# A change to a kernel

A Trainium2 kernel in raw Bass. Each change is traced through the code before it is run; then its result is given, and at the end why.

## The kernel

This version passes the check below. Parts that the changes do not touch are left out, as marked.

~~~python
from contextlib import ExitStack
import numpy as np
import concourse.bass as bass
from concourse import mybir
ALU = mybir.AluOpType
ACT = mybir.ActivationFunctionType
AX = mybir.AxisListType.X
F32 = mybir.dt.float32
BF16 = mybir.dt.bfloat16
U32 = mybir.dt.uint32
T = 64
D = 256
KT = D // 128
SK = 6272
TILE = 128
NT = SK // TILE
SUB = 4
CHUNK = SUB * TILE
TWO = 2 * TILE
NC = -(-NT // SUB)
X3_PAIRS = NC // 2
SCORED = 12
PARTS = NT // SCORED
PROB_GROUPS = PARTS
LAST_IN = 2
X1_TILES = tuple(SCORED + (b == LAST_IN) for b in range(PARTS))
X1_FROM = tuple(TILE * sum(X1_TILES[:b]) for b in range(PARTS))
NH = 16
HD = 16
PAIRS = NH // 2
FD = 64
GROUPS = 8
GD = 128
NQ = 2 * GROUPS
# ... lines 35 to 40 left out
MAGIC = 12582912.0
# ... lines 42 to 47 stand in the diff
    return TILE * subs(c)
def span(c):
    return slice(CHUNK * c, CHUNK * c + width(c))
# ... lines 51 to 100 left out
def pack_piece(name, a):
    tr = lambda n: k_major(np.ascontiguousarray(a[n].T))
    cat = lambda *p: np.concatenate(p, 1)
    last = int(name[-1]) if name[-1].isdigit() else 0
    half = lambda n, i: k_major(np.ascontiguousarray(a[n][1024 * i:1024 * (i + 1)].T))
# ... lines 106 to 168 left out
    if name.startswith("f3_up"):
        _, first, end = F3_UP[last]
# ... lines 171 to 175 left out
    _, first, end = F3_DOWN[last]
# ... lines 177 to 262 left out
def perceiver(nc, io, first=0, last=11):
# ... lines 264 to 270 left out
    piece_from, at = {}, 0
    for s, n, w in PIECES:
        piece_from[n] = at
        at += w
    with ExitStack() as stack:
# ... lines 276 to 278 left out
        shared = {
# ... lines 280 to 309 left out
# ... lines 310 to 315 stand in the diff
        }
        shared_by = {name: by for by, signals in shared.items() for name, _, _ in signals}
        def sem(name):
            name = shared_by.get(name, name)
            if name not in sems:
                sems[name] = stack.enter_context(nc.semaphore(name))
            return sems[name]
        def since(name, n):
            for other, s, times in shared[shared_by[name]]:
                if other == name:
                    return n
                if runs(s):
                    n = n + times
# ... lines 329 to 332 left out
        ring = sb("ring", [128, NSLOT, SLOT])
# ... lines 334 to 344 left out
        S = sb("S", [128, SK])
# ... lines 346 to 349 left out
        x2_keys = sb("x2_keys", [128, 2, CHUNK])
        x2_probsT = sb("x2_probsT", [TILE, 2, 512])
        x2_q = sb("x2_q", [128, 128])
        ps = stack.enter_context(nc.psum_tensor("ps", [128, 8, 512], F32))
        psf = ps[:, :, :].rearrange("p b n -> p (b n)")
        def bank(b, n=512, p=128):
            return ps[0:p, b, 0:n]
# ... lines 357 to 365 left out
        def scratch(a, n, p=128):
            return S[0:p, a:a + n]
        def cut(ap, *dims):
            if len(dims) == 2:
                return ap.rearrange("p (a b) -> p a b", a=dims[0])
            return ap.rearrange("p (a b c) -> p a b c", a=dims[0], b=dims[1])
        def spread(ap, axis, n):
            shape = list(ap.shape)
            return ap.unsqueeze(axis).broadcast_to(shape[:axis] + [n] + shape[axis:])
# ... lines 375 to 381 left out
        def weights_here(eng, name):
            n = piece_no[name]
            if n in late:
                eng.wait_ge(sem("weights_late"), 16 * (late.index(n) + 1))
                return
            eng.wait_ge(sem(f"weights_in{n % NSLOT}"), 16 * (n // NSLOT + 1))
        weights_used = sem("weights_used")
        steps = {"dve": 0, "act": 0, "pool": 0}
        def link(eng, name, ins):
            steps[name] += 1
            ins.then_inc(sem(name + "_step"), 1)
            eng.wait_ge(sem(name + "_step"), steps[name])
        def busy(pe, n, b):
            product = C("ident").bitcast(BF16)
            moving = consts[:, 0:256].bitcast(BF16)
            for _ in range(n):
                pe.matmul(ps[:, b, :], product[:, 0:128], moving, start=True, stop=True)
        norms = [n for s in range(12) if runs(s) for n in {6: [6.5], 8: [8.5, 8]}.get(s, [s])]
# ... lines 400 to 405 stand in the diff
        def norm_scale(dve, n, out):
            dve.wait_ge(sem("rstd_ready"), norm_no[n] + 1)
            dve.tensor_scalar(out[:, :], x[:, :], moments[:, 0:1], rstd[:, 0:1], ALU.subtract, ALU.mult).then_inc(sem("norm_ready"), 1)
# ... lines 409 to 414 left out
        def norm_centred_vector(dve, n, meanwhile=None):
            norm_moments(dve)
            dve.tensor_scalar(xn[:, :], x[:, :], moments[:, 0:1], None, ALU.subtract).then_inc(sem("norm_ready"), 1)
# ... lines 418 to 425 left out
        def norm_pool(pool, n):
# ... lines 427 to 430 left out
# ... lines 431 to 442 stand in the diff
                ins = pe.transpose(ps[:, 7, k * T:(k + 1) * T], src[:, k * 128:(k + 1) * 128], C("ident")[0:T, 0:T])
            ins.then_inc(sem("normT_psum"), 1)
        def norm_scalar(act, n):
            act.wait_ge(sem("normT_psum"), transposed_no[n] + 1)
            act.copy(xnT[:, :, 0, :], cut(bank(7, KT * T), KT, T)).then_inc(sem("normT_ready"), 1)
        def normT_here(eng, n):
            eng.wait_ge(sem("normT_ready"), transposed_no[n] + 1)
# ... lines 450 to 452 left out
            pool.tensor_tensor(x[:, :], x[:, :], R(name), ALU.add).then_inc(sem("x_biased"), 1)
        def residual_vector(dve, s, product, ready):
            dve.wait_ge(*ready)
            if s in biased:
                dve.wait_ge(sem("x_biased"), biased.index(s) + 1)
            link(dve, "dve", dve.tensor_tensor(x[:, :], x[:, :], product, ALU.add))
# ... lines 459 to 465 stand in the diff
                ins = pe.transpose(ps[:, 7, n * T:(n + 1) * T], src[:, n * 128:(n + 1) * 128], C("ident")[0:T, 0:T])
            ins.then_inc(sem("attendedT_psum"), 1)
            project_out(pe, s, w, piece)
        def project_out(pe, s, w, piece=None):
            k = outs.index(s)
# ... lines 471 to 519 left out
        def mha_tensor(pe, s, n, meanwhile=None):
# ... lines 521 to 543 left out
            if masked:
                for c in range(2):
# ... lines 546 to 552 stand in the diff
                ins.then_inc(sem("mha_qkT_psum"), 1)
                busy(pe, BUSY_MHA[s][1], 4)
            for c in range(2):
                pe.wait_ge(sem("mha_keys_ready"), 2 * u + c + 1)
                for half in range(2):
                    part = keys[:, half, mha_part(g, c), :].rearrange("p h t -> p (h t)")
                    ins = pe.matmul(ps[rows_of(half), m_scores_bank[c], 0:g // 2 * T], m_qT[:, half, :], part, start=not masked, stop=True,
                                    skip_group_check=True)
                ins.then_inc(sem("mha_scores_psum"), 1)
# ... lines 562 to 568 stand in the diff
                    a = g // 2 * c + 2 * j
# ... lines 570 to 581 left out
            pe.wait_ge(sem("attended"), outs.index(s) + 1)
            pe.transpose(ps[:, 7, 0:128], m_attended, C("ident")).then_inc(sem("attendedT_psum"), 1)
            (project_dims if s == 8 else project_out)(pe, s, w[:, 1536:2048], MHA[s]["piece"])
        def mha_vector(dve, s):
# ... lines 586 to 626 left out
            else:
# ... lines 628 to 632 left out
                if m["rope"]:
                    link(dve, "dve", ins)
                    table, half = C(m["rope"][0]), m["rope"][1]
# ... lines 636 to 679 left out
        def self_attention(s, bias):
# ... lines 681 to 683 left out
            def dve_(dve):
# ... lines 685 to 695 left out
                residual_vector(dve, s, bank(6, D, T), (sem("projected"), outs.index(s) + 1))
# ... lines 697 to 705 stand in the diff
                mha_pool(pool, s)
# ... lines 707 to 738 left out
        def f0_tensor(pe):
# ... lines 740 to 762 left out
            busy(pe, 2, 4)
            pe.wait_ge(sem("f0_hT"), since("f0_hT", 1))
# ... lines 765 to 770 stand in the diff
        def silu_vector(dve, act, g, u, done):
            link(dve, "dve", dve.scalar_tensor_tensor(act, act, 1.0, g, ALU.add, ALU.mult))
            dve.scalar_tensor_tensor(act, act, 0.5, u, ALU.mult, ALU.mult).then_inc(done, 1)
        def f0_vector(dve):
            norm_vector(dve, 2)
            quantise(dve, 5, 6, 7)
            for part, (hidden, g, u) in enumerate(f0_parts):
# ... lines 778 to 784 left out
            dve.tensor_scalar(f0_exp, f0_l, f0_max, None, ALU.subtract).then_inc(sem("f0_shifted"), 1)
# ... lines 786 to 788 left out
            link(dve, "dve", dve.tensor_reduce(f0_sum, f0_exp, AX, ALU.add))
            link(dve, "dve", dve.reciprocal(f0_sum, f0_sum))
            link(dve, "dve", dve.tensor_scalar(f0_exp, f0_exp, f0_sum, None, ALU.mult))
            link(dve, "dve", dve.tensor_reduce(f0_weight, f0_exp, AX, ALU.add))
            dve.wait_ge(sem("f0_out_psum"), since("f0_out_psum", 1))
            for c in range(2):
                link(dve, "dve", dve.tensor_tensor(x[:, :], x[:, :], ps[rows_of(c), 6, 0:D], ALU.add))
# ... lines 796 to 801 stand in the diff
# ... lines 802 to 805 left out
            act.copy(f0_h, cut(bank(2), 4, 2 * T)).then_inc(sem("f0_hT"), 1)
            act.copy(f0_small_h, ps[:, 3, 0:T]).then_inc(sem("f0_small_hT"), 1)
# ... lines 808 to 828 left out
        def f1_tensor(pe):
# ... lines 830 to 879 left out
# ... lines 880 to 885 stand in the diff
                turn(n)
# ... lines 887 to 892 left out
        def f1_vector(dve):
# ... lines 894 to 920 left out
            if runs(6):
                dve.wait_ge(sem("x2_first_in"), 16)
# ... lines 923 to 929 left out
# ... lines 930 to 935 stand in the diff
# ... lines 936 to 940 left out
            def copy(n):
                act.wait_ge(sem("f1_hT_psum"), since("f1_hT_psum", n + 1))
                act.copy(f1_h[:, 2 * n:2 * n + 2, :], cut(ps[:, 6 + n % 2, 0:2 * T], 2, T)).then_inc(sem("f1_hT"), 1)
# ... lines 944 to 962 left out
        def f2_tensor(pe):
            norm_tensor(pe, 8.5, xr)
            def meanwhile():
# ... lines 966 to 1169 left out
        def f3_tensor(pe):
# ... lines 1171 to 1202 left out
            def output(q):
                pe.wait_ge(sem("f3_hT"), since("f3_hT", q + 1))
                for j in f3_tiles(q):
                    name, first = [(name, first) for name, first, end in F3_DOWN if first <= j < end][0]
# ... lines 1207 to 1280 left out
            sp.dma_start(sw_ctxT[i], io["ctxT"][:, :, span(i)]).then_inc(sem(f"ctx_in{i}"), 16)
        def sweep_first_half(sp, half):
            tokens = slice(TWO * half, TWO * half + TWO)
            sp.dma_start(sw_ctxT[0][:, :, tokens], io["ctxT"][:, :, tokens]).then_inc(sem("ctx_first" if half == 0 else "ctx_in0"), 16)
# ... lines 1285 to 1288 left out
                    sp.dma_start(sw_ctxT[ph], io["ctxT"][:, :, ds((i * 2 + ph + 2) * CHUNK, CHUNK)]).then_inc(sem(f"ctx_in{ph}"), 16)
            sp.wait_ge(sem("sw_vk_psum"), SUB * (NC - 2))
            sp.dma_start(sw_ctxT[0][:, :, 0:width(NC - 1)], io["ctxT"][:, :, span(NC - 1)]).then_inc(sem("ctx_in0"), 16)
        def sweep_tensor(pe):
# ... lines 1293 to 1295 left out
                    pe.wait_ge(sem("ctx_first"), 16)
# ... lines 1297 to 1366 left out
            pe.wait_ge(sem("sw_zeros"), 1)
# ... lines 1368 to 1372 left out
            pe.wait_ge(sem("key_weights_in"), 16)
            keys_T(0, 0, 0, 2, 1)
            warm(2)
            pe.wait_ge(sem("vk_weights_in"), 16)
# ... lines 1377 to 1388 left out
            last = 2 * (NC - 1)
# ... lines 1390 to 1397 left out
            pe.wait_ge(sem("sw_sums_copied"), 1)
            for k in range(KT):
                ins = pe.transpose(ps[:, sw_keys_bank, 128 * k:128 * k + 128], sw_sums_copy[:, k, :], C("ident"))
            ins.then_inc(sem("sw_sumsT_psum"), 1)
        def sweep_scalar(act):
# ... lines 1403 to 1429 left out
            last = 2 * (NC - 1)
# ... lines 1431 to 1433 left out
            act.copy(sw_sums_copy, cut(bank(sw_sums_bank, 256), KT, 128)).then_inc(sem("sw_sums_copied"), 1)
            act.wait_ge(sem("sw_sumsT_psum"), 1)
            total = cut(bank(sw_keys_bank, 256), PAIRS, 32)
            for e in range(2):
                half = slice(T * e, T * e + T)
                act.copy(sweep_sums[half, :, HD * e:HD * e + HD], total[half, :, 0:HD]).then_inc(sem("sw_sums"), 1)
                act.copy(sweep_sums[half, :, 32 + e:33 + e], total[half, :, HD:HD + 1]).then_inc(sem("sw_sums"), 1)
        def sweep_vector(dve):
            dve.memset(bank(sw_sums_bank, 256), 0.0).then_inc(sem("sw_sums_zeros"), 1)
            dve.wait_ge(sem("kv1_in"), 16)
            dve.wait_ge(sem("sw_zeros"), 1)
            dve.wait_ge(sem("mask_in"), 16)
            key = cut(sw_key, NH, HD)
# ... lines 1447 to 1498 left out
            for i in range(NC // 2):
                four_pairs(i)
                if i == 0:
# ... lines 1502 to 1507 stand in the diff
# ... lines 1508 to 1511 left out
        def quantise(dve, *parts):
            for part in parts:
# ... lines 1514 to 1516 left out
                dve.tensor_tensor(cut(value_int16[part % 2][:, 0:(b - a) * D], b - a, D), vals[0:TILE, a:b, :],
                                  spread(value_inv, 1, b - a), ALU.mult).then_inc(sem("values_rounded"), 1)
# ... lines 1519 to 1524 left out
        def sweep_pool(pool):
            pool.memset(sw_value_absmax, 0.0).then_inc(sem("sw_zeros"), 1)
# ... lines 1527 to 1533 left out
# ... lines 1534 to 1542 stand in the diff
            for o in range(KT):
                for k in range(KT):
# ... lines 1545 to 1557 stand in the diff
                ins = pe.matmul(ps[0:T, 2, 34 * j:34 * j + 34], x0_features[:, j, :], sweep_sums[:, j, :], start=True, stop=True)
            ins.then_inc(sem("x0_sums_psum"), 1)
            out_tensor(pe, 0, attended, w[:, 1024:1536], "x0")
        def x0_vector(dve):
# ... lines 1562 to 1573 left out
            residual_vector(dve, 0, bank(6, D, T), (sem("projected"), outs.index(0) + 1))
        def x0_scalar(act):
# ... lines 1576 to 1579 left out
                   .then_inc(sem("x0_qT"), 1)
# ... lines 1581 to 1587 stand in the diff
            pool.partition_all_reduce(value_step[:, :], sw_value_absmax, 128, bass.bass_isa.ReduceOp.max).then_inc(sem("value_max"), 1)
# ... lines 1589 to 1592 left out
        keys_room = x2_keys[:, :, :].rearrange("p a n -> p (a n)")
# ... lines 1594 to 1612 left out
        def x1_probsT(j, e):
            a, n = X1_FROM[e], TILE * X1_TILES[e]
            if e == 0:
                place = x1_scores_of[j % 2][:, a + n // 2:a + n]
            elif e == LAST_IN:
                place = keys_room[:, 0:n // 2]
            else:
                place = wide_flat[:, 768 * (e // 2):768 * (e // 2) + n // 2]
# ... lines 1621 to 1631 left out
        def x1_last_pieces(e):
            last = [(6, 384, 1536, 128)] if e == LAST_IN else []
            return [(3 * (e - 2) + q, 0, 512 * q, 512) for q in range(3)] + last
        def x1_last_place(e, a, n):
            place = x1_probsT(PAIRS - 1, e).rearrange("p s q -> p (s q)").bitcast(mybir.dt.int16)
            return place[:, a:a + n]
        def x1_tensor(pe):
# ... lines 1639 to 1641 left out
            w = W("x1")
# ... lines 1643 to 1649 stand in the diff
                    a = 512 * i + 128 * j
                    ins = pe.transpose(ps[:, X1_TURNED[i], j * T:(j + 1) * T], x1_q_rows[:, a:a + 128], C("ident")[0:T, 0:T])
                ins.then_inc(sem("x1_qT_psum"), 1)
            busy(pe, 3, 3)
            def scores(j, b):
                m = PARTS * j + b
# ... lines 1656 to 1671 left out
                ins.then_inc(sem("x1_scores_psum"), 1)
# ... lines 1673 to 1682 left out
            def weigh(j, e):
                pe.wait_ge(*x1_turned(j, e))
                if e == 0:
                    if j + 1 < PAIRS:
                        pe.wait_ge(sem("x1_scores"), since("x1_scores", PARTS * (j + 1) + LAST_IN + 1))
# ... lines 1688 to 1692 left out
                                    start=e == 0 and s == 0, stop=e == PROB_GROUPS - 1 and s == n - 1)
# ... lines 1694 to 1699 stand in the diff
            pe.wait_ge(sem("values_narrowed"), 9)
            for j in range(PAIRS):
                if j == PAIRS - 1:
                    pe.wait_ge(sem("x1_scores"), since("x1_scores", PARTS * PAIRS))
# ... lines 1704 to 1728 left out
        def x1_vector(dve):
# ... lines 1730 to 1749 left out
                dve.wait_ge(sem("x1_scores_psum"), since("x1_scores_psum", PARTS * j + b + 1))
# ... lines 1751 to 1777 left out
            def copy_last(e, i):
# ... lines 1779 to 1781 left out
                dve.wait_ge(sem("x1_last_psum"), since("x1_last_psum", 4 * (e - 2) + i + 1))
# ... lines 1783 to 1788 stand in the diff
                if j + 1 < PAIRS:
                    for b in range(PARTS):
# ... lines 1791 to 1806 left out
            ins.then_inc(sem("attended"), 1)
# ... lines 1808 to 1814 stand in the diff
                a, n = X1_FROM[e], TILE * X1_TILES[e]
# ... lines 1816 to 1837 left out
        x2_dev = wide
# ... lines 1839 to 1841 left out
        x2_max, x2_sum, x2_small = sb("x2_max", [128, NC + 1]), sb("x2_sum", [128, NC + 1]), sb("x2_small", [128, 4])
# ... lines 1843 to 1865 left out
        x2_wk_mean = x2_small[:, 1:3]
        x2_var, x2_inv = cut(x2_max[:, 0:2 * SUB], 2, SUB), cut(x2_sum[:, 0:2 * SUB], 2, SUB)
        x2_dev_flat = x2_dev[:, :, :].rearrange("p a n -> p (a n)")
        x2_inv_smooth = x2_dev_flat[:, 1024:1024 + 2 * NQ]
# ... lines 1870 to 1875 stand in the diff
        ctxT = keysT[:, :, TILE:]
        ctx_and_ones = vals_room[0:TILE, :].rearrange("p (n d) -> p n d", n=NT)
# ... lines 1878 to 1884 stand in the diff
            dve.tensor_scalar(x2_wk_mean, x2_wk_mean, 1.0 / GD, None, ALU.mult).then_inc(sem("x2_wk_sum"), 1)
            dve.wait_ge(sem("x2_wk_sum"), g * 2 + 2)
            dve.tensor_tensor(x2_wk, of_group, spread(x2_wk_mean, 2, GD), ALU.subtract).then_inc(sem("x2_wk_ready"), 1)
        def x2_key_bank(g, c):
            return 4 + c if isinstance(g, int) and g == 0 and c < 2 else c % 3
        def x2_tensor(pe):
            def keys(g, c, parts=range(KT)):
                if c == 0:
                    pe.wait_ge(sem("x2_wk_ready"), g + 1)
                    if not (isinstance(g, int) and g == 0):
                        pe.wait_ge(sem("x2_squared"), g * NC)
                elif c >= 3:
                    pe.wait_ge(sem("x2_squared"), g * NC + (c - 2))
# ... lines 1898 to 1901 left out
                        ins.then_inc(sem("x2_keys_psum"), 1)
            pe.wait_ge(sem("ctxT_in"), 16 * KT)
# ... lines 1904 to 1909 left out
            def block(i):
                name, which, _ = x2_blocks[i]
# ... lines 1912 to 1954 left out
            def variance(g, c):
                pe.wait_ge(sem("x2_square_low"), g * NC + (c + 1))
                if c >= 1 or not (isinstance(g, int) and g == 0):
                    pe.wait_ge(sem("x2_var_read"), g * NC + c)
                for s in range(subs(c)):
# ... lines 1960 to 1962 left out
# ... lines 1963 to 1969 stand in the diff
                    pe.wait_ge(sem("x2_scores"), since("x2_scores", g * NC + (c - 1)))
                elif not (isinstance(g, int) and g == 0):
# ... lines 1972 to 1978 left out
                ins.then_inc(sem("x2_scores_psum"), 1)
# ... lines 1980 to 2019 left out
            def change(scored, weighed, ahead):
# ... lines 2021 to 2036 left out
                if scored is None:
                    project(2, 4)
                if weighed is not None:
                    values(weighed)
            def step(scored, weighed, ahead, between={}):
                for c in range(NC):
# ... lines 2043 to 2049 stand in the diff
                            scores(scored, c + 1)
# ... lines 2051 to 2081 left out
        def x2_vector(dve):
# ... lines 2083 to 2100 left out
            key_weights = lambda g, before=None: x2_key_weights(dve, g, before)
# ... lines 2102 to 2133 left out
                dve.wait_ge(sem("x2_squared"), g * NC + (c + 1))
# ... lines 2135 to 2149 left out
                dve.wait_ge(sem("x2_scores_psum"), since("x2_scores_psum", g * NC + (c + 1)))
# ... lines 2151 to 2203 left out
                    dve.wait_ge(sem("x2_scores_psum"), since("x2_scores_psum", scored * NC + NC))
# ... lines 2205 to 2295 left out
            dve.wait_ge(sem("x2_cross_done"), GROUPS)
            round_heads(2 * NQ - 2, 2 * NQ)
            dve.wait_ge(sem("x2_out_psum"), since("x2_out_psum", 1))
            for c in range(2):
                link(dve, "dve", dve.scalar_tensor_tensor(x[:, :], ps[rows_of(c), 0, 0:D], x2_small[0:T, 0:1], x[:, :], ALU.mult, ALU.add))
        def round_vector(dve, wide, narrow, power, out):
# ... lines 2302 to 2305 left out
            link(dve, "dve", dve.tensor_tensor(out, narrow, wide, ALU.add))
# ... lines 2307 to 2313 stand in the diff
                    act.wait_ge(sem("x2_scores_psum"), since("x2_scores_psum", g * NC))
                act.copy(x2_keys[:, c % 2, 0:width(c)], ps[:, x2_key_bank(g, c), 0:width(c)]).then_inc(sem("x2_keys_ready"), 1)
            def square(g, c):
                if c >= 2:
# ... lines 2318 to 2324 stand in the diff
            src = cut(bank(7, KT * T), KT, T)
# ... lines 2326 to 2378 left out
            act.copy(x2_mean, C("mean128")[:, 0:1]).then_inc(sem("x2_mean_ready"), 1)
            def change(scored, weighed, ahead):
# ... lines 2381 to 2385 left out
                if weighed is not None:
                    copy_mix(weighed)
                if scored is not None:
                    exp(scored, 0)
                if weighed is not None:
                    copy_cross(weighed)
                if scored is not None:
# ... lines 2393 to 2403 stand in the diff
            normalise(1)
# ... lines 2405 to 2410 stand in the diff
# ... lines 2411 to 2415 left out
            with act.Fori(1, GROUPS - 2) as g:
                g = act.snap(g, max_val=GROUPS - 3)
# ... lines 2418 to 2468 left out
            pe.wait_ge(sem("ctxT_in"), 16 * KT)
# ... lines 2470 to 2604 left out
        def reload_ctxT(sp):
            for k in range(KT):
                if runs(3):
                    sp.wait_ge(sem("x1_scores_psum"), since("x1_scores_psum", PARTS * (PAIRS // KT) * (k + 1)))
                sp.dma_start(ctxT[:, k, :], io["ctxT"][:, k, :]).then_inc(sem("ctxT_in"), 16)
        def reload_ctxN(sp):
            if runs(3):
                sp.wait_ge(sem("attended"), outs.index(3) + 1)
            sp.dma_start(ctxN, io["ctxN"]).then_inc(sem("ctxN_in"), 16)
        block = stack.enter_context(nc.Block())
        @block.sync
        def _(sp):
            n_first = min(len(pieces), NSLOT)
            def load(n):
# ... lines 2619 to 2637 stand in the diff
                        load_late(k)
            def load_late(n):
                _, name, w = pieces[n]
                a = piece_from[name]
                sp.dma_start(W(name), io["weights"][:, a:a + w]).then_inc(sem("weights_late"), 16)
            if sweep:
                a, n_keys = piece_from["pre"], KT * D
                sp.dma_start(W("pre")[:, 0:n_keys], io["weights"][:, a:a + n_keys]).then_inc(sem("key_weights_in"), 16)
                SWEEP_LOADS[2](sp, 0)
                both, from_both = cut(W("pre")[:, n_keys:], KT, 3 * D), cut(io["weights"][:, a + n_keys:a + pieces[0][2]], KT, 3 * D)
                sp.dma_start(both[:, :, 0:2 * D], from_both[:, :, 0:2 * D]).then_inc(sem("vk_weights_in"), 16)
            kv1, kv1_end = row_bias_at["kv1"][0], sum(row_bias_at["kv1"])
            sp.dma_start(row_biases[:, kv1:kv1_end], io["row_biases"][:, kv1:kv1_end]).then_inc(sem("kv1_in"), 16)
            if sweep:
                sp.dma_start(both[:, :, 2 * D:], from_both[:, :, 2 * D:]).then_inc(sem("weights_in0"), 16)
                sp.wait_ge(sem("ctx_first"), 16)
# ... lines 2654 to 2656 left out
                sp.dma_start(consts[:, :], io["constants"]).then_inc(sem("constants_in"), 16)
                SWEEP_LOADS[0](sp, 1)
            sp.dma_start(x[:, :], io["x"]).then_inc(sem("x_in"), 16)
            for a, b in ((0, kv1), (kv1_end, n_row_biases)):
                sp.dma_start(row_biases[:, a:b], io["row_biases"][:, a:b]).then_inc(sem("params_in"), 16)
            if not runs(5) and (runs(6) or runs(9)):
                reload_ctxT(sp)
                reload_ctxN(sp)
# ... lines 2665 to 2670 stand in the diff
                if n in late:
# ... lines 2672 to 2676 left out
                load(n)
            sp.wait_ge(sem("latent_done"), 1)
            sp.dma_start(io["out"], x[:, :]).then_inc(sem("stored"), 16)
            sp.wait_ge(sem("stored"), 16)
        @block.tensor
        def _(pe):
# ... lines 2683 to 2690 left out
        def _(dve):
# ... lines 2692 to 2703 left out
        def _(act):
# ... lines 2705 to 2719 left out
        def _(pool):
# ... lines 2721 to 2727 left out
def kernel(**inputs):
# ... lines 2729 to 2732 left out
    io = {n: nc.dram_tensor(n, v.shape, F32, kind="ExternalInput").ap() for n, v in arrays.items()}
    io["out"] = nc.dram_tensor("out", (T, D), F32, kind="ExternalOutput").ap()
# ... lines 2735 to 2737 left out
~~~

## The check

Each version is built for the chip and then run in the instruction-level simulator with its race detector on. The run must end, and the outputs must be finite and agree with the reference within bounds. A version can fail by a data race, a semaphore race, a deadlock, NaN or inf, wrong values, a read of memory that it has not written, or a refusal by the build. The simulator fills memory that was never written with NaN and refuses most reads of bytes that still belong to an earlier tile.

## Change 1, to the kernel above

~~~diff
--- before.py
+++ after.py
@@ -42,6 +42,13 @@
 LN255 = float(np.log(255.0))
 SLOT = 2048
 NSLOT = 4
+KEPT = ((1, 3), (GROUPS - 1, 3), (1, 5), (GROUPS - 1, 5), (1, 7), (GROUPS - 1, 7), (1, 9), (GROUPS - 1, 9), (1, 11))
+KEPT_GROUPS = (1, GROUPS - 1)
+KEPT_LOADS = ((0, 3), (1, 5), (0, 7), (1, 9), (1, 9))
+KEPT_LOAD_OF = (0, 0, 1, 1, 2, 2, 3, 4, None)
+KEPT_LOAD_DONE = (0, 0, 2, 4, 7)
+KEPT_BANK = (4, 5, 4, 5, 5, 3, 6, 1, 5)
+KEPT_AT = (2432, 2944, 2432, 2944, 2432, 2944, 4800, 3968, 4608)
 def subs(c):
     return min(SUB, NT - SUB * c)
 def width(c):
@@ -310,6 +317,15 @@
             "low_psum": (("f1_low_psum", 5, 1), ("f1_lows_psum", 5, 1), ("f2_low_psum", 8, 1)),
             "narrowT_psum": (("f1_down_lowT_psum", 5, 1),),
             "narrowT_ready": (("f1_down_lowT_ready", 5, 1),),
+            "key_weights": (("key_weights_in", 0, 16), ("kept_weights_in", 0, 32)),
+            "zeros": (("sw_zeros", 0, 1), ("kept_weights", 0, 1)),
+            "x2_loads": (("x2_first_in", 6, 16), ("x2_kept_in", 6, 16 * len(KEPT))),
+            "first_ctx": (("ctx_first", 0, 16), ("kept_ctx0", 0, 32)),
+            "vk_weights": (("vk_weights_in", 0, 16), ("kept_ctx1", 0, 48)),
+            "sums_turned": (("sw_sumsT_psum", 0, 1), ("kept_psum", 0, len(KEPT))),
+            "sums_copied": (("sw_sums_copied", 0, 1), ("kept_copied", 0, len(KEPT))),
+            "kv1_and_kept": (("kv1_in", 0, 16), ("kept_stored0", 0, 80)),
+            "mask_and_kept": (("mask_in", 0, 16), ("kept_stored1", 0, 64)),
             "x2_heads_psum": (("x2_const_psum", 6, 2), ("x2_core_psum", 6, 1), ("x2_coreT_psum", 6, 1), ("x2_core_out_psum", 6, 1)),
             "x2_heads_step": (("x2_const_ready", 6, 2), ("x2_v_ready", 6, 1), ("x2_core_exp", 6, 1), ("x2_coreT", 6, 1),
                               ("x2_core_done", 6, 1)),
@@ -400,6 +416,66 @@
         norm_no = {n: k for k, n in enumerate(norms)}
         transposed = [n for n in norms if n != 8]
         transposed_no = {n: k for k, n in enumerate(transposed)}
+        kept_units = KEPT if first == 0 and last >= 6 else ()
+        kept_order = sorted(range(len(kept_units)), key=lambda u: kept_units[u])
+        kept_keys = nc.dram_tensor("kept_keys", (len(KEPT), 128, CHUNK), F32).ap()
+        kept_weights = ring[:, 2, SLOT - 512:SLOT].rearrange("p (g k n) -> p g k n", g=2, k=KT)
+        kept_weights_flat = cut(ring[:, 2, SLOT - 512:SLOT], 4, GD)
+        kept_ctx = [cut(x2_keys[:, :, :].rearrange("p a n -> p (a n)"), KT, CHUNK),
+                    cut(x2_probsT[:, :, :].rearrange("p a n -> p (a n)"), KT, CHUNK)]
+        kept_pieces = [0]
+        def kept_load_no(i):
+            return sum(1 for place, _ in KEPT_LOADS[:i + 1] if place == KEPT_LOADS[i][0])
+        def keep(pe, n):
+            for piece in range(kept_pieces[0], kept_pieces[0] + n):
+                u, (half, k) = piece // 4, divmod(piece % 4, KT)
+                g, c = kept_units[u]
+                load = KEPT_LOAD_OF[u]
+                if piece % 4 == 0:
+                    if u == 0:
+                        pe.wait_ge(sem("kept_weights"), since("kept_weights", 1))
+                    if u >= 2:
+                        pe.wait_ge(sem("kept_copied"), since("kept_copied", u))
+                    if load is None:
+                        pe.wait_ge(sem("ctxT_in"), 16 * KT)
+                    else:
+                        pe.wait_ge(sem(f"kept_ctx{KEPT_LOADS[load][0]}"), since(f"kept_ctx{KEPT_LOADS[load][0]}", 16 * kept_load_no(load)))
+                a = TWO * half
+                if load is None:
+                    source = ctxT[:, k, CHUNK * c + a:CHUNK * c + a + TWO]
+                else:
+                    source = kept_ctx[KEPT_LOADS[load][0]][:, k, a:a + TWO]
+                ins = pe.matmul(ps[:, KEPT_BANK[u], a:a + TWO], kept_weights[:, KEPT_GROUPS.index(g), k, :], source,
+                                start=k == 0, stop=k == KT - 1)
+                if piece % 4 == 3:
+                    ins.then_inc(sem("kept_psum"), 1)
+            kept_pieces[0] += n
+        def copy_kept(act, u):
+            if kept_units:
+                act.wait_ge(sem("kept_psum"), since("kept_psum", u + 1))
+                if u >= 2:
+                    act.wait_ge(sem(f"kept_stored{u % 2}"), since(f"kept_stored{u % 2}", 16 * (u // 2)))
+                act.copy(scratch(KEPT_AT[u], CHUNK), bank(KEPT_BANK[u])).then_inc(sem("kept_copied"), 1)
+        def store_kept(sp, u):
+            if kept_units:
+                sp.wait_ge(sem("kept_copied"), since("kept_copied", u + 1))
+                sp.dma_start(kept_keys[u], scratch(KEPT_AT[u], CHUNK)).then_inc(sem(f"kept_stored{u % 2}"), 16)
+        def kept_stored(eng, units):
+            for s in range(2):
+                n = len([u for u in range(units) if u % 2 == s])
+                eng.wait_ge(sem(f"kept_stored{s}"), since(f"kept_stored{s}", 16 * n))
+        def load_kept_ctx(sp, i):
+            if kept_units:
+                place, c = KEPT_LOADS[i]
+                if i >= 2:
+                    sp.wait_ge(sem("kept_psum"), since("kept_psum", KEPT_LOAD_DONE[i]))
+                sp.dma_start(kept_ctx[place], io["ctxT"][:, :, span(c)]).then_inc(sem(f"kept_ctx{place}"), 16)
+        def centre_kept_weights(dve):
+            mean = x2_small[:, 0:4]
+            dve.wait_ge(sem("kept_weights_in"), since("kept_weights_in", 16 * len(KEPT_GROUPS)))
+            link(dve, "dve", dve.tensor_reduce(mean, kept_weights_flat, AX, ALU.add))
+            link(dve, "dve", dve.tensor_scalar(mean, mean, 1.0 / GD, None, ALU.mult))
+            dve.tensor_tensor(kept_weights_flat, kept_weights_flat, spread(mean, 2, GD), ALU.subtract).then_inc(sem("kept_weights"), 1)
         def norm_moments(dve):
             link(dve, "dve", dve.bn_stats(stats[:, :], x[:, :]))
             link(dve, "dve", dve.bn_aggr(moments[:, :], stats[:, :]))
@@ -431,12 +507,15 @@
             pool.tensor_tensor(rstd[:, :], var_eps[:, :], C("neg_half")[0:T, :], ALU.pow).then_inc(sem("rstd_ready"), 1)
         BUSY_NORM = {1: (9, 4), 2: (9, 4), 3: (8, 3), 4: (6, 3), 5: (8, 4), 6.5: (0, 3), 7: (8, 4), 8.5: (9, 4), 9: (9, 3),
                      10: (4, 1), 11: (4, 5)}
-        BUSY_OUT = {0: (8, 3), 1: (2, 5), 3: (3, 5), 4: (2, 5), 7: (2, 5), 9: (2, 5)}
+        KEPT_NORM = {1: 4, 2: 4, 3: 4, 4: 3, 5: 4} if kept_units else {}
+        BUSY_OUT = {0: (8, 3), 1: (2, 4), 3: (3, 5), 4: (2, 5), 7: (2, 5), 9: (2, 5)}
         BUSY_MHA = {1: (3, 4, 4), 4: (7, 4, 4), 7: (7, 5, 6), 8: (0, 0, 4)}
         def norm_tensor(pe, n, src=xn):
             if transposed_no[n] == 0:
                 pe.wait_ge(sem("constants_in"), 16)
-            if n in BUSY_NORM:
+            if n in KEPT_NORM:
+                keep(pe, KEPT_NORM[n])
+            elif n in BUSY_NORM:
                 busy(pe, *BUSY_NORM[n])
             pe.wait_ge(sem("norm_ready"), norm_no[n] + 1)
             for k in range(KT):
@@ -459,7 +538,9 @@
         outs = [s for s in (0, 1, 3, 4, 7, 8, 9) if runs(s)]
         def out_tensor(pe, s, src, w, piece=None):
             k = outs.index(s)
-            if s in BUSY_OUT:
+            if s == 0 and kept_units:
+                keep(pe, 4)
+            elif s in BUSY_OUT:
                 busy(pe, *BUSY_OUT[s])
             pe.wait_ge(sem("attended"), k + 1)
             for n in range(KT):
@@ -546,7 +627,11 @@
                     pe.matmul(bank(m_scores_bank[c], g // 2 * T), whole(C("ident")), spread(whole(C("tri_neg")), 1, g // 2),
                               start=True, stop=False, skip_group_check=True)
             if s in mha_by_rows:
-                busy(pe, BUSY_MHA[s][0], 4)
+                if s == 4 and kept_units:
+                    keep(pe, 1)
+                    busy(pe, BUSY_MHA[s][0] - 2, 4)
+                else:
+                    busy(pe, BUSY_MHA[s][0], 4)
                 pe.wait_ge(sem("mha_qk_ready"), mha_by_rows.index(s) + 1)
                 for k in range(KT):
                     ins = pe.transpose(ps[:, 2, 128 * k:128 * k + 128], m_qkv[:, 128 * k:128 * k + 128], C("ident"))
@@ -562,7 +647,9 @@
             if meanwhile:
                 meanwhile()
             for c in range(2):
-                if not meanwhile:
+                if s == 1 and kept_units:
+                    keep(pe, 2)
+                elif not meanwhile:
                     busy(pe, BUSY_MHA[s][2], 4)
                 pe.wait_ge(sem("mha_exp_ready"), 2 * u + c + 1)
                 for j in range(g // 4):
@@ -697,9 +784,13 @@
             def act_(act):
                 norm_scalar(act, s)
                 if s == 1:
+                    copy_kept(act, 2)
                     narrow_values(act, 3)
+                if s == 4:
+                    copy_kept(act, 7)
                 mha_scalar(act, s)
                 if s == 1:
+                    copy_kept(act, 3)
                     narrow_values(act, 4)
             def pool_(pool):
                 norm_pool(pool, s)
@@ -765,6 +856,8 @@
             weights_here(pe, "f0_down")
             split_down(pe, 6, f0_h, W("f0_down"))
             pe.wait_ge(sem("f0_small_hT"), 1)
+            if kept_units:
+                pe.wait_ge(sem("kept_copied"), since("kept_copied", 5))
             pe.matmul(bank(5, D, T), f0_small_h, w[:, 512:768], start=True, stop=True).then_inc(sem("f0_out_psum"), 1)
             pe.wait_ge(sem("f0_out_psum"), since("f0_out_psum", 1))
             pe.sem_inc(weights_used, 2)
@@ -796,6 +889,7 @@
             link(dve, "dve", dve.scalar_tensor_tensor(x[:, :], bank(5, D, T), f0_weight, x[:, :], ALU.mult, ALU.add))
         def f0_scalar(act):
             norm_scalar(act, 2)
+            copy_kept(act, 4)
             narrow_values(act, 5)
             act.wait_ge(sem("f0_part_psum"), 1)
             act.activation(f0_act, bank(0), ACT.Tanh, scale=0.5).then_inc(sem("f0_tanh"), 1)
@@ -880,6 +974,8 @@
             up(0)
             up(1)
             up(2)
+            if kept_units:
+                pe.wait_ge(sem("kept_copied"), since("kept_copied", 9))
             up(3)
             turn(0)
             for n in range(1, 4):
@@ -930,6 +1026,7 @@
             link(dve, "dve", dve.tensor_tensor(x[:, :], x[:, :], ps[rows_of(1), 0, 0:D], ALU.add))
         def f1_scalar(act):
             norm_scalar(act, 5)
+            copy_kept(act, 8)
             act.wait_ge(sem("f1_shifted"), since("f1_shifted", 1))
             act.activation(f1_p, f1_p, ACT.Exp).then_inc(sem("f1_router_exp"), 1)
             def tanh(n):
@@ -1502,6 +1599,8 @@
                     dve.wait_ge(sem("x_in"), 16)
                     if runs(0):
                         norm_vector(dve, 0)
+                if i == 1 and kept_units:
+                    centre_kept_weights(dve)
             pair_step(2 * (NC - 1), 0, subs(NC - 1))
             largest(NC - 1, subs(NC - 1))
         def value_steps(dve):
@@ -1534,9 +1633,14 @@
         x0_part = scratch(640, D, T).rearrange("p (j e d) -> p j e d", e=2, d=HD)
         x0_den = cut(scratch(896, NH, T), PAIRS, 2)
         def x0_tensor(pe):
-            busy(pe, 2, 3)
+            def while_waiting():
+                if kept_units:
+                    keep(pe, 1)
+                else:
+                    busy(pe, 2, 3)
+            while_waiting()
             norm_tensor(pe, 0)
-            busy(pe, 2, 3)
+            while_waiting()
             normT_here(pe, 0)
             weights_here(pe, "x0")
             w = W("x0")
@@ -1545,13 +1649,13 @@
                     ins = pe.matmul(ps[:, 0, o * T:(o + 1) * T], w[:, 256 * k + 128 * o:256 * k + 128 * o + 128], xnT[:, k, 0, :],
                                     start=k == 0, stop=k == KT - 1)
             ins.then_inc(sem("x0_qT_psum"), 1)
-            busy(pe, 2, 3)
+            while_waiting()
             pe.wait_ge(sem("x0_qT"), 2)
             for j in range(PAIRS):
                 ins = pe.matmul(ps[:, 1, j * T:(j + 1) * T], w[:, 512 + 128 * (j % 4):640 + 128 * (j % 4)], x0_qT[:, j // 4, :],
                                 start=True, stop=True)
             ins.then_inc(sem("x0_features_psum"), 1)
-            busy(pe, 2, 3)
+            while_waiting()
             pe.wait_ge(sem("x0_features"), 1)
             pe.wait_ge(sem("sw_sums"), 4)
             for j in range(PAIRS):
@@ -1581,7 +1685,9 @@
             act.wait_ge(sem("x0_features_psum"), 1)
             act.activation(x0_features, cut(bank(1), PAIRS, T), ACT.Relu).then_inc(sem("x0_features"), 1)
             narrow_values(act, 0, 1)
+            copy_kept(act, 0)
             out_scalar(act, 0)
+            copy_kept(act, 1)
             narrow_values(act, 2)
         def x0_pool(pool):
             pool.wait_ge(sem("sw_value_max"), 2 * NC)
@@ -1643,7 +1749,10 @@
             for k in range(KT):
                 ins = pe.matmul(bank(0, D, T), xnT[:, k, 0, :], w[:, D * k:D * k + D], start=k == 0, stop=k == KT - 1)
             ins.then_inc(sem("x1_q_psum"), 1)
-            busy(pe, 9, 3)
+            if kept_units:
+                keep(pe, 4)
+            else:
+                busy(pe, 9, 3)
             for i in range(2):
                 pe.wait_ge(sem("x1_q_ready"), since("x1_q_ready", i + 1))
                 for j in range(4):
@@ -1694,6 +1803,8 @@
                 ins.then_inc(sem("x1_weighed"), 1)
             scores(0, 0)
             scores(0, 1)
+            if kept_units:
+                pe.wait_ge(sem("kept_copied"), since("kept_copied", 7))
             for p, b in ((0, 2), (0, 3), (1, 0), (1, 1)):
                 busy(pe, 4, 6)
                 scores(p, b)
@@ -1783,6 +1894,10 @@
                 dve.tensor_scalar(x1_last_place(e, a, n), ps[:, b, at:at + n], 2.0 ** 24, None, ALU.mult)\
                    .then_inc(x1_turned(PAIRS - 1, e)[0], 4 if e == LAST_IN else 8)
             for b in range(PARTS):
+                if b == 1 and kept_units:
+                    kept_stored(dve, 6)
+                if b == PARTS - 1 and kept_units:
+                    kept_stored(dve, 7)
                 score(0, b)
             exp_bias(0)
             for j in range(PAIRS):
@@ -1808,7 +1923,9 @@
             residual_vector(dve, 3, bank(6, D, T), (sem("projected"), outs.index(3) + 1))
         def x1_scalar(act):
             norm_scalar(act, 3)
+            copy_kept(act, 5)
             narrow_values(act, 8)
+            copy_kept(act, 6)
             def exp(j, e):
                 if e == 0:
                     act.wait_ge(sem("x1_bias_ready"), since("x1_bias_ready", j + 1))
@@ -1870,6 +1987,18 @@
         x2_narrow, x2_power = x2_keys[:, 0, :].bitcast(BF16), x2_keys[:, 1, :].bitcast(BF16)
         x2_rounded = (0, NQ, 2 * NQ - 2)
         x2_mean = sw_value_part[:, 0:1].bitcast(BF16)[:, 0:1]
+        def kept(g, c):
+            return isinstance(g, int) and (g, c) in kept_units
+        def not_made(g, c):
+            if isinstance(g, int):
+                return len([u for u in kept_units if u <= (g, c)])
+            return len([u for u in kept_units if u[0] == 1])
+        def kept_here(eng, g, c):
+            eng.wait_ge(sem("x2_kept_in"), since("x2_kept_in", 16 * not_made(g, c)))
+        def load_kept(sp, u):
+            g, c = kept_units[u]
+            sp.wait_ge(sem("x2_scores_psum"), since("x2_scores_psum", g * NC + (c - 1)))
+            sp.dma_start(x2_keys[:, c % 2, :], kept_keys[u]).then_inc(sem("x2_kept_in"), 16)
         def high_half(c):
             return x2_dev[:, c % 2, 0:width(c)].bitcast(BF16).rearrange("p (n h) -> p n h", h=2)[:, :, 1]
         x2_low = [sw_key_both[:, i, :].bitcast(BF16) for i in range(2)]
@@ -1878,7 +2007,7 @@
         ctxN = ctx_and_ones[:, :, 0:D]
         def x2_key_weights(dve, g, before=None):
             if before is not None:
-                dve.wait_ge(sem("x2_keys_psum"), before * NC + NC)
+                dve.wait_ge(sem("x2_keys_psum"), before * NC + (NC - not_made(before, NC - 1)))
             of_group = x2_wk if isinstance(g, int) and g == 0 else cut(W("x2_kx"), KT, 1024)[:, :, ds(g * GD, GD)]
             dve.tensor_reduce(x2_wk_mean, of_group, AX, ALU.add).then_inc(sem("x2_wk_sum"), 1)
             dve.wait_ge(sem("x2_wk_sum"), g * 2 + 1)
@@ -1963,7 +2092,10 @@
                     ins = pe.matmul(ps[:, 7, a:a + 1], x2_low[c % 2][:, tile_of], x2_mean, start=False, stop=True)
                 ins.then_inc(sem("x2_keys_var"), 1)
             def scores(g, c):
-                pe.wait_ge(sem("x2_keys_ready"), g * NC + (c + 1))
+                if kept(g, c):
+                    kept_here(pe, g, c)
+                else:
+                    pe.wait_ge(sem("x2_keys_ready"), g * NC + (c + 1 - not_made(g, c)))
                 if c == 0:
                     pe.wait_ge(sem("x2_tile_ready"), since("x2_tile_ready", g * 2 + 2))
                 if c >= 2:
@@ -2043,7 +2175,7 @@
                     if weighed is not None:
                         weigh(weighed, c)
                     if scored is not None:
-                        if c + 3 < NC:
+                        if c + 3 < NC and not kept(scored, c + 3):
                             keys(scored, c + 3)
                         if c + 1 < NC:
                             variance(scored, c + 1)
@@ -2307,7 +2439,7 @@
             return dve.tensor_tensor(out, out, wide, ALU.subtract)
         def x2_scalar(act):
             def copy_keys(g, c):
-                act.wait_ge(sem("x2_keys_psum"), g * NC + (c + 1))
+                act.wait_ge(sem("x2_keys_psum"), g * NC + (c + 1 - not_made(g, c)))
                 if c >= 2:
                     act.wait_ge(sem("x2_scores_psum"), since("x2_scores_psum", g * NC + (c - 1)))
                 elif c == 0 and not (isinstance(g, int) and g == 0):
@@ -2318,7 +2450,12 @@
                     act.wait_ge(sem("x2_keys_var"), g * NC + (c - 1))
                 elif not (isinstance(g, int) and g == 0):
                     act.wait_ge(sem("x2_keys_var"), g * NC)
-                act.activation(x2_dev[:, c % 2, 0:width(c)], ps[:, x2_key_bank(g, c), 0:width(c)], ACT.Square).then_inc(sem("x2_squared"), 1)
+                if kept(g, c):
+                    kept_here(act, g, c)
+                    source = x2_keys[:, c % 2, 0:width(c)]
+                else:
+                    source = ps[:, x2_key_bank(g, c), 0:width(c)]
+                act.activation(x2_dev[:, c % 2, 0:width(c)], source, ACT.Square).then_inc(sem("x2_squared"), 1)
             copy_keys(0, 0)
             square(0, 0)
             act.wait_ge(sem("normT_psum"), transposed_no[6.5] + 1)
@@ -2393,11 +2530,14 @@
                     exp(scored, 1)
             def step(scored, weighed, ahead, between={}):
                 for c in range(NC):
-                    if scored is not None and c + 2 < NC:
+                    ahead_kept = scored is not None and c + 2 < NC and kept(scored, c + 2)
+                    if scored is not None and c + 2 < NC and not ahead_kept:
                         copy_keys(scored, c + 2)
                         square(scored, c + 2)
                     if weighed is not None and c + 2 < NC:
                         exp(weighed, c + 2)
+                    if ahead_kept:
+                        square(scored, c + 2)
                     if c in between:
                         between[c]()
                 change(scored, weighed, ahead)
@@ -2405,6 +2545,8 @@
             take_heads(0)
             normalise(2)
             take_heads(1)
+            if kept_units:
+                kept_stored(act, len(kept_units))
             copy_const(0)
             take_heads(2)
             copy_const(1)
@@ -2619,19 +2761,42 @@
                 _, name, w = pieces[n]
                 a = piece_from[name]
                 sp.dma_start(W(name), io["weights"][:, a:a + w]).then_inc(sem(f"weights_in{n % NSLOT}"), 16)
+                if name == "f0_up":
+                    store_kept(sp, 0)
+                    load_kept_ctx(sp, 2)
+                    store_kept(sp, 1)
+                if name == "f0_routed":
+                    store_kept(sp, 2)
+                    load_kept_ctx(sp, 3)
+                    store_kept(sp, 3)
+                if name == "f0_down":
+                    store_kept(sp, 4)
                 if name == "f1_lora":
+                    store_kept(sp, 5)
+                    store_kept(sp, 6)
                     if runs(3):
                         sp.wait_ge(sem("values_narrowed"), 9)
                         for j in range(PAIRS):
                             for e in range(PROB_GROUPS):
                                 if j < PAIRS - 1 or e not in X1_BY_TENSOR:
                                     x1_turn(sp, j, e)
+                    if kept_units:
+                        sp.wait_ge(sem("x1_scores_psum"), since("x1_scores_psum", PARTS * PAIRS))
+                    load_kept_ctx(sp, 4)
                     reload_ctxT(sp)
+                if name == "f1_experts0":
+                    store_kept(sp, 7)
                 if name == "f1_experts3" and runs(6):
                     first = piece_from["x2_kx"]
                     sp.dma_start(x2_wk, cut(io["weights"][:, first:first + KT * 1024], KT, 1024)[:, :, 0:GD]).then_inc(sem("x2_first_in"), 16)
+                    store_kept(sp, 8)
                 if name == "x2_vx":
                     reload_ctxN(sp)
+                if name == "x2_proj1" and kept_units:
+                    kept_stored(sp, len(kept_units))
+                    sp.wait_ge(sem("x2_first_in"), 16)
+                    for u in kept_order:
+                        load_kept(sp, u)
                 if late and name == "f3_up1":
                     sp.wait_ge(sem("x3_scores_psum"), since("x3_scores_psum", X3_PAIRS + 1))
                     for k in late:
@@ -2665,6 +2830,15 @@
             for n in range(2 if sweep else 0, n_first):
                 load(n)
             sp.dma_start(filter_sb[:, :], io["filterT"]).then_inc(sem("params_in"), 16)
+            if kept_units:
+                sp.wait_ge(sem("key_weights_in"), 16)
+                sp.wait_ge(sem("vk_weights_in"), 16)
+                first_key = piece_from["x2_kx"]
+                for i, g in enumerate(KEPT_GROUPS):
+                    of_group = cut(io["weights"][:, first_key:first_key + KT * 1024], KT, 1024)[:, :, g * GD:g * GD + GD]
+                    sp.dma_start(kept_weights[:, i, :, :], of_group).then_inc(sem("kept_weights_in"), 16)
+                for i in range(2):
+                    load_kept_ctx(sp, i)
             if sweep:
                 SWEEP_LOADS[1](sp)
             for n in range(n_first, len(pieces)):
~~~

### Trace

1. Hunks in order.
- Constants: nine kept units (g, c), five context loads, banks, and offsets in S.
- `shared`: nine semaphores, each an older signal followed by a kept one.
- Helpers: `keep`, `copy_kept`, `store_kept`, `kept_stored`, `load_kept_ctx`, `centre_kept_weights`; buffers are ring slot 2's last 512 columns, x2_keys, x2_probsT, DRAM `kept_keys`.
- `busy` calls become `keep` in norms 1 to 5, out 0, mha 1 and 4, x0, x1; BUSY_OUT[1] moves from bank 5 to 4.
- ACT copies are placed in x0, s1, f0, x1, s4, f1; PE, DVE and ACT gain guards.
- X2: key matmuls and copies skipped for kept units, counts lowered by `not_made`, loads from `kept_keys`.
- SP: stores and loads are threaded into the weight stream.

2. Piece count. x0 calls `while_waiting` four times: 4 pieces (unit 0). `out_tensor` for 0 adds 4 (unit 1). Norm 1 adds 4 (unit 2), mha 1 adds 2+2 (unit 3), norm 2 adds 4 (unit 4), norm 3 adds 4 (unit 5), x1 adds 4 (unit 6), norm 4 adds 3 and mha 4 adds 1 (unit 7), norm 5 adds 4 (unit 8). The total is 36 = 9·4. The mha 1 form replaces `elif not meanwhile`, so it also runs if a `meanwhile` exists; the total still closes.

3. Which load serves each unit? Units 0,1 use load 0 (c=3), 2,3 load 1 (c=5), 4,5 load 2 (c=7), 6 load 3 (c=9, place 1), 7 load 4 (c=9, place 1), 8 ctxT at c=11. NC = ceil(49/4) = 13, so c=11 is a full chunk. `kept_load_no` for loads 0..4 gives 1, 1, 2, 2, 3. Place 0 totals 32 and place 1 totals 48, matching `shared`. KEPT_LOAD_DONE gives 2 before load 2, 4 before load 3, 7 before load 4: each waits for the last reader of the old chunk. Loads 0 and 1 write x2_keys and x2_probsT early.

4. Is x2_keys free between? `keys_room = x2_keys...` is used by `x1_probsT` for e == LAST_IN, n = 13·128 = 1664, taking columns 0 to 831 of x2_keys (place 0). x1's turned probabilities follow unit 5's read, which happens in norm_tensor(3); PE issues x1's scores later in program order, and the DVE/ACT chain starts from those scores. x2_probsT (place 1) is read by unit 6 in x1 before the scores. Whether x1 uses x2_probsT too is in left-out lines. Load 4 waits for `kept_psum` 7 and `x1_scores_psum` at PARTS·PAIRS, so all score matmuls are done. The printed places of x1's turned probabilities are scores, keys_room and wide.

5. Shared semaphores. `since(name, n)` adds every earlier signal that runs. "vk_weights": vk 16, then kept_ctx1; SP waits `vk_weights_in` 16 before load 1, and PE waits the same 16 in the sweep. Could kept_ctx1's increments fill that 16? SP's wait precedes load 1, so no. "key_weights" has the same form. "first_ctx": SP has `sp.wait_ge(sem("ctx_first"), 16)` before later work. "zeros": kept_weights comes from DVE after DVE itself waits `sw_zeros` 1; PE's `sw_zeros` wait of 1 at the start is reached by the pool memset alone, because the DVE increment follows that wait. "sums_turned": sw_sumsT_psum is incremented by PE ahead of keep. Is keep issued only after `sweep_tensor`? x0_tensor follows the sweep in PE order. ACT's `sw_sumsT_psum` wait of 1 can be met only by the first increment, from the same engine. "sums_copied" is ACT only.

6. "kv1_and_kept": kv1_in 16, then kept_stored0. The stores are issued on SP; does SP know kv1 has landed? Store 0 waits `kept_copied` 1, ACT's copy waits `kept_psum`, which waits `kept_weights` from DVE, and DVE waits `kv1_in` at sweep start and later signals. Ordered. `mask_in` closes the same way through DVE's printed wait. kept_stored0: units 0,2,4,6,8 = 80; kept_stored1: four = 64. Two stores on one semaphore: store u+2 waits copy u+2, and ACT's `copy_kept` for u>=2 waits 16·(u//2). Thus increments are serial.

7. "x2_loads": x2_first_in 16, then nine loads. SP waits `x2_first_in` 16 and then issues load_kept in `kept_order`. sorted by (g,c): (1,3),(1,5),(1,7),(1,9),(1,11),(7,3),(7,5),(7,7),(7,9). Each load waits for `x2_scores_psum` of g·NC + c−1. Load (1,5) waits count 13+4 = 17, meaning scores (1,0) to (1,3) finished. Scores (1,3) needs kept_here at not_made(1,3) = 1, so load (1,3) has completed before load (1,5) is issued. Serial again; waits on 16·n are exact.

8. x2_keys parity. Load (1,3) overwrites x2_keys[:, 1], last used by chunk 1; it waits count 13+2 = 15, so scores (1,0),(1,1) are done. For the previous occupant written by ACT `copy_keys(1,1)`: read by scores(1,1), done. Chunk 5's load overwrites chunk 3; chunk 3's `square` reads x2_keys on ACT. Is that ordered? Scores(1,3) on PE finishing does not show that ACT's square of (1,3) finished. PE's step at c issues keys(c+3), variance(c+1), then `scores(scored, c + 1)`. Variance(1,3) waits `x2_square_low` g·NC+4, which follows DVE's wait on `x2_squared` g·NC+4. Variance precedes scores(1,3) on PE, so the square is done.
   Copy after kept: copy_keys(1,4) writes half 0 and (1,5) half 1. `copy_keys(1,12)` waits scores count 13+11, half 0, fine.

9. Counts. `x2_keys_psum` for a general (g,c) uses g·NC + (c+1 − not_made(g,c)). For g=1, c=4: not_made is 1. For register g in 2..6: five. Does g=7 subtract all? not_made(7,12) counts all nine. `x2_keys_ready` likewise. In the step, (1,3) is made by `keys(scored, c + 3)` at c=0, printed as skipped; (7,3) too. `keys` at c>=3 still waits x2_squared g·NC + (c−2), and squares stay counted for kept chunks. In groups 1 and 7 the key bank for chunk c is c%3; keys c+3 reuses bank c%3, last used by c or, when that was kept, an older chunk. Waits hold.
   Is the x2 scalar's g concrete for 1 and 7? ACT has `act.Fori(1, GROUPS - 2)` with `g = act.snap(g, max_val=GROUPS - 3)`, max 5. So the loop variable runs 1..5, and scored is plausibly g+1 = 2..6, leaving 1 and 7 unrolled. The constants KEPT_GROUPS = (1, GROUPS−1) match. The body is left out.
   `change` prefetches keys(ahead, 0..2); kept c begins at 3, and step's `c + 2` reaches 3 at c=1. Good.

10. `copy_keys(c==0)` for g=2 waits x2_scores_psum g·NC = 26, after all of group 1. Key-weight overwrite: `x2_key_weights` writes x2_wk_mean and weights once `x2_keys_psum` for `before` is complete: before=1 gives 13+13−5 = 21. Correct.

11. ACT deadlock? In step, a kept chunk makes `exp(weighed, c+2)` precede `square`. Square (1,3) waits load (1,3), which waits scores (1,1); PE issues scores(1,1) at c=0 after weigh(0,0) and variance(1,1). Weigh(0,0) needs exp(0,0) from change. ACT at c=1: exp(0,3), then square (1,3). exp(0,3) needs weigh(0,1), through DVE; PE issues weigh(0,1) at c=1, first thing, before variance(1,2). Variance(1,2) needs square(1,2), done at c=0. Scores(1,2) precede variance(1,3). No cycle.

12. Kept weights: ring slot 2's last 512 columns. Slot 2 holds pieces n%4==2, the third being loaded early; if it filled 2048 columns the load would collide. The widths are left out. Unit 8 in norm 5 reads the weights last, while later slot-2 pieces may load earlier; widths are not printed.

13. PSUM banks. Unit 2 bank 4, unit 3 bank 5; BUSY_OUT[1] moved to 4. Unit 3 is copied after mha_scalar, before f0's bank 5 write; f0's added wait of 5 covers units 3 and 4. Out 1's busy writes bank 4 while unit 2 was copied earlier: mha's `attended` chain does not explicitly involve it, but keep of unit 4 is later. ACT issues copy_kept(2) before mha_scalar, and PE waits `mha_exp_ready` from that later ACT work; FIFO ACT closes it. If mha 1 is by rows, its own `busy(...,4)` after `mha_qkT_psum` may write bank 4 while ACT copies unit 2, though. BUSY_MHA[1][1] = 4, and it would run at mha qkT time only if mha 1 is by rows. Does PE first wait on ACT? norm_tensor(1) does the keep, then transposes; ACT does `norm_scalar`, incrementing normT_ready, then copy_kept(2). PE waits normT_ready, issues qkv, then waits `mha_qk_ready` in the row form. Whether mha 1 is by rows, and whether ACT produces that signal, is in left-out lines.
   Unit 7: bank 1, copied before mha_scalar(4); unit 6 is guarded by wait 7 before scores in x1, unit 8 by wait 9 before up(3).

14. S offsets: units at 2432, 2944; x1 DVE waits stores 6 before score b=1 (1536 onwards) and 7 before b=3. Unit 5 at 2944 to 3455, X1_FROM[2]=3072: covered. Unit 6 at 4800 to 5311, X1_FROM[3] = 128·37 = 4736: covered. Units 7 (3968) and 8 (4608) follow x1; load_kept waits all stores through `kept_stored`, and ACT's wait precedes copy_const.

15. Weighing: counts, serial semaphores and S guards all close. The riskiest access is unit 2's bank 4 against mha 1's busy, and the ring tail, both resting on unprinted lines; no printed line shows a fault. The forecast is a pass, with PSUM or ring races the main residual.

Verdict before the run: it passes the check (chance of passing: 66 in 100).

### Result

The version passed the check. It also gave the right result on a Trainium2 chip.

## Why change 1 passed

A near version failed with a data race:

~~~text
PsumBankConflict: PSUM bank conflict (core 0): PE WRITE(ps) and the earlier DVE READ(ps) both use PSUM bank 6, partitions 0-31, and nothing orders them: the earlier instruction is DVE instruction #666 and engine PE is only synchronized with DVE instructions through #665.
Prior Instruction I-5429 : DVE TensorTensor wait:S[x_biased]>=4 out=[dt.float32@x_sb_set:[[256, 64], [1, 256]]] in=[dt.float32@x_sb_set:[[256, 64], [1, 256]], dt.float32@ps_set+3072:[[4096, 64], [1, 256]]] op=AluOpType.add  update:S[dve_step]++1
[cut]
~~~

From that version to this one:

~~~diff
--- before.py
+++ after.py
@@ -48,5 +48,5 @@
 KEPT_LOAD_OF = (0, 0, 1, 1, 2, 2, 3, 4, None)
 KEPT_LOAD_DONE = (0, 0, 2, 4, 7)
-KEPT_BANK = (4, 5, 4, 5, 5, 3, 6, 1, 6)
+KEPT_BANK = (4, 5, 4, 5, 5, 3, 6, 1, 5)
 KEPT_AT = (2432, 2944, 2432, 2944, 2432, 2944, 4800, 3968, 4608)
 def subs(c):
@@ -975,7 +975,7 @@
             up(1)
             up(2)
-            up(3)
             if kept_units:
                 pe.wait_ge(sem("kept_copied"), since("kept_copied", 9))
+            up(3)
             turn(0)
             for n in range(1, 4):
~~~

The tightest place is unit 8, made by `keep(pe, KEPT_NORM[n])` in `norm_tensor(pe, 5)`. That call stands before `pe.wait_ge(sem("norm_ready"), norm_no[n] + 1)`, so PE has not yet waited for the preceding residual add. `residual_vector(dve, s, bank(6, D, T), ...)` reads bank 6.

The near version put unit 8 in bank 6. Its message names a PE write against a DVE TensorTensor reading bank 6, with PE synchronized only through #665. The reader is likely layer 4's residual, since it adds into x after `x_biased` reaches 4.

Here `KEPT_BANK` ends in 5. Among the printed DVE reads, f0's `bank(5, D, T)` is covered by PE's norm wait for layer 3. x1's `copy_last`, whose pieces for `e` = 3 seem to take banks 3 to 5 (the line that unpacks them is left out), is covered by the norm wait for layer 4. Unit 6 may use bank 6 because its `keep` follows `norm_tensor(pe, 3)`.

The moved wait on `kept_copied` 9 now precedes `up(3)`, so ACT's copy of unit 8 ends first; that `up(3)` writes bank 5 is likely, its lines being left out. Before, the wait guarded `turn(0)`, whose output ACT's `copy(0)` reads from bank 6.

The Trainium skill's PSUM page gives the rule: two engines must not touch one bank and quadrant unordered. The message applies it.

The trace in hindsight. The forecast was right, but no step asked whether unit 8's first write could meet an earlier reader. Step 13 gave only its end: "unit 8 by wait 9 before up(3)".

Step 8 is false in "and (1,5) half 1": (1,5) is in `KEPT`, so no `copy_keys` runs; a DMA fills that half. Step 2 is false in "replaces `elif not meanwhile`": the removed line is `if not meanwhile:`.

The other counts recompute: 36 pieces, context totals 32 and 48, 15, 17, 21, 24, and X1_FROM 3072 and 4736.

Step 9's "plausibly g+1" and its prefetch of keys 0 to 2, and step 11's order of exp(0,3) after weigh(0,1), rested on left-out lines. The pass settles, for the simulator, the doubts on the ring tail (step 12) and bank 4 (step 13).

To carry over. When idle TensorE filler becomes real work placed before a wait, check for each unit which engine last read its PSUM bank and whether TensorE has already waited for that read. Then check that the wait for the copy-out precedes the next write of that bank.
